# A change to a kernel

A Trainium2 kernel in raw Bass. Each change is traced through the code before it is run; then its result is given, and at the end why.

## The inputs

From the reference program:

~~~python
kernel_name = 'mk_hybrid_d1_jaxref_r8_4f3e2b'
~~~

The reference program's inputs, by name, type and shape:

~~~text
L0_attn_a_x: float32 [2, 1024, 128]
L0_attn_a_Wq1: float32 [128, 128]
L0_attn_a_Wq2: float32 [128, 128]
L0_attn_a_Wk1: float32 [128, 128]
L0_attn_a_Wk2: float32 [128, 128]
L0_attn_a_Wv: float32 [128, 256]
L0_attn_a_Wc: float32 [256, 128]
L0_attn_a_lq1: float32 [16, 8]
L0_attn_a_lk1: float32 [16, 8]
L0_attn_a_lq2: float32 [16, 8]
L0_attn_a_lk2: float32 [16, 8]
L0_attn_b_Wq: float32 [128, 1024]
L0_attn_b_Wk: float32 [128, 1024]
L0_attn_b_Wv: float32 [128, 1024]
L0_attn_b_Wo: float32 [1024, 128]
L0_attn_b_Wa: float32 [128, 16]
L0_attn_b_ba: float32 [16]
L0_ffn_router_w: float32 [8, 128]
L0_ffn_w_gate: float32 [8, 128, 512]
L0_ffn_w_up: float32 [8, 128, 512]
L0_ffn_w_down: float32 [8, 512, 128]
~~~

## The kernel

This version passes the check below. Parts that the changes do not touch are left out, as marked.

~~~python
import math
from contextlib import ExitStack
import concourse.bass as bass
from concourse import mybir
F32 = mybir.dt.float32
BF16 = mybir.dt.bfloat16
U32 = mybir.dt.uint32
ALU = mybir.AluOpType
ACT = mybir.ActivationFunctionType
AX = mybir.AxisListType
P = 128
LAMBDA_INIT = 0.8 - 0.6 * math.exp(-0.3 * (2 - 1))
# ... lines 13 to 18 left out
    def __init__(self, eng, sem, base=0):
        self.eng, self.sem, self.n, self.base = eng, sem, 0, base
# ... lines 21 to 32 left out
        last = nc.vector.max(top[:, t, :], lg[:, t, :])
    chain.link(last)
    for t in tiles:
        last = nc.vector.max_index(tid[:, t, :], top[:, t, :], lg[:, t, :])
    chain.link(last)
def mark_experts(nc, chain, route, first, n):
    E = Router.E
    tid, tidf, OH, M, ioe = (route[k] for k in ("tid", "tidf", "OH", "M", "ioe"))
    ts = slice(first, first + n)
    chain.link(nc.vector.tensor_copy(tidf[:, ts], tid[:, ts, 0:2]))
    for k in range(2):
        last = nc.vector.tensor_tensor(OH[:, k, ts], ioe[:].unsqueeze(1).to_broadcast([P, n, E]),
                                       tidf[:, ts, k].unsqueeze(2).to_broadcast([P, n, E]), ALU.is_equal)
# ... lines 46 to 48 left out
    NB, NTOK, D, H, HS = 2, 1024, 128, 16, 8
    NT = NB * NTOK // P
# ... lines 51 to 60 left out
    E = Router.E
    with ExitStack() as ctx:
        def sb(name, shape, dt=F32):
            return ctx.enter_context(nc.sbuf_tensor(name, shape, dt))
        def sem(name):
            return nc.alloc_semaphore(name)
        NQ = 3
        half = NQ * 2 * NTOK // 2
# ... lines 69 to 73 left out
        QS, KS = (W3[:, i * half:(i + 1) * half].bitcast(BF16).rearrange("p (s h n) -> p s h n", s=NQ, h=2)
                  for i in range(2))
# ... lines 76 to 92 left out
        XNT, W, WVC = behind[:, 0:NTOK * NB], behind[:, 2048:2560].rearrange("p (i n) -> p i n", i=4), behind[:, 2560:2816]
        WCX = sb("WCX", [P, 2, P + E])
        LX, RWC, sdev = route["LX"], route["RWC"], norm["sd"]
# ... lines 96 to 232 left out
                    def turned_copy(q):
                        act.wait_ge(xt_done, q + 1)
                        nc.scalar.activation(XNT[:, q * 512:(q + 1) * 512], tp[:, q % 2, :], ACT.Copy).then_inc(xt_copied, 1)
# ... lines 236 to 280 left out
                    def reciprocal(b):
                        dve.wait_ge(ln_sd, b + 1)
                        chain.link(nc.vector.reciprocal(rstd[:, BT * b:BT * b + BT], sdev[:, BT * b:BT * b + BT]))
# ... lines 284 to 917 left out
    E, TOPK, FF = 8, 2, 512
    NT = 16
    SLOTS = NT * TOPK + E - 1
def load_experts(nc, sp, W3, io, loaded):
    E, FF = Router.E, Router.FF
# ... lines 923 to 928 left out
def moe(nc, tag, X, W3, ident, scratch, norm, route, statistics_done, deviations_done, experts_loaded, loads, store=None, follow=None):
    E, FF, NT, SLOTS = Router.E, Router.FF, Router.NT, Router.SLOTS
    FK = FF // P
    NTOK, ROWS = NT * P, 2 * NT * P
    NQ, TQ = 4, 4
    XD, YD = scratch["xn"], scratch["yd"]
# ... lines 935 to 938 left out
    with ExitStack() as ctx:
        def sb(name, shape, dt=F32):
            return ctx.enter_context(nc.sbuf_tensor(f"{tag}_{name}", shape, dt))
        def ps(name, shape):
            return ctx.enter_context(nc.psum_tensor(f"{tag}_{name}", shape, F32))
        def sems(names):
            return [nc.alloc_semaphore(f"{tag}_{name}") for name in names.split()]
        stats, mv, sd, rstd, shift = norm["stats"], norm["mv"], norm["sd"], sb("rstd", [P, NT]), sb("shift", [P, NT])
        XN = sb("XN", [P, NT, P])
        ones, tri = route["ones"], route["tri"]
        ones_f, iot, iop = sb("ones_f", [P, E]), sb("iot", [P, NT]), sb("iop", [P, 1])
        ios, spare = sb("ios", [1, SLOTS]), sb("spare", [P, SLOTS])
        slot_no, lane_no = sb("slot_no", [P, SLOTS, PI], BF16), sb("lane_no", [P, P, PI], BF16)
# ... lines 952 to 958 stand in the diff
        posi, sloti, placei = (sb(k, [P, 2 * NT], U32) for k in ("posi", "sloti", "placei"))
        slotb, placeb = (sb(k, [P, PC, PI], BF16) for k in ("slotb", "placeb"))
        marks, place_oh = sb("marks", [P, PC, 3, SLOTS, PI], BF16), sb("place_oh", [P, PC, P, PI], BF16)
        sover, sef, etab = sb("sover", [1, SLOTS, E]), sb("sef", [1, SLOTS]), sb("etab", [1, SLOTS], U32)
# ... lines 963 to 967 left out
        GB = sb("GB", [P, NQ, 2, TQ, P]) if follow is None else follow["GB"]
# ... lines 969 to 978 left out
        w_copied, xt_done, xt_copied, g_done, u_done, silu_done, h_ready, y_done, y_copied = sems(
            "w_copied xt_done xt_copied g_done u_done silu_done h_ready y_done y_copied")
        gathered = [sems(f"gathered{q}0 gathered{q}1") for q in range(NQ)] if follow is None else follow["gathered"]
        weighted, first_added, summed = sems("weighted first_added summed")
# ... lines 983 to 985 left out
        def quarter(q):
            return slice(TQ * q, TQ * q + TQ)
# ... lines 988 to 993 left out
        with nc.Block() as block:
            @block.sync
            def _(sp):
                for q in range(NQ):
                    sp.wait_ge(xn_ready, TQ * q + TQ)
# ... lines 999 to 1005 stand in the diff
                    for q in range(NQ):
                        sp.wait_ge(summed, q + 1)
# ... lines 1008 to 1033 left out
                    nc.gpsimd.tensor_copy(follow["WAX"][:, 16:], route["RWC"][:])
# ... lines 1035 to 1108 left out
                def unread_products(count):
                    for _ in range(count):
                        nc.tensor.transpose(UP[:, 1, 0:P], ident[:], ident[:])
# ... lines 1112 to 1115 left out
            def _(act):
# ... lines 1117 to 1120 left out
                act.wait_ge(shift_ready, 1)
                for t in range(NT):
                    nc.scalar.activation(XN[:, t, :], X[:, t, :], ACT.Identity, scale=rstd[:, t:t + 1],
                                         bias=shift[:, t:t + 1]).then_inc(xn_ready, 1)
# ... lines 1125 to 1131 stand in the diff
                def silu(s):
                    act.wait_ge(g_done, s + 1)
                    nc.scalar.activation(gs[:, s % 2], GP[:, s % 2], ACT.Silu).then_inc(silu_done, 1)
# ... lines 1135 to 1152 left out
                def weigh(q):
                    act.wait_ge(gathered[q][1], 16)
                    for t in range(TQ):
                        nc.scalar.activation(GB[:, q, 1, t], GB[:, q, 1, t], ACT.Copy,
                                             scale=wts[:, 1, TQ * q + t:TQ * q + t + 1]).then_inc(weighted, 1)
# ... lines 1158 to 1161 left out
                else:
                    for c in range(2):
# ... lines 1164 to 1169 stand in the diff
            def _(dve):
                chain = Chain(dve, step_done)
# ... lines 1172 to 1253 left out
                for q in range(NQ if follow is None else 0):
# ... lines 1255 to 1260 left out
                    dve.wait_ge(weighted, TQ * q + TQ)
                    dve.wait_ge(first_added, q + 1)
                    nc.vector.tensor_tensor(X[:, quarter(q), :], X[:, quarter(q), :], GB[:, q, 1], ALU.add)\
                      .then_inc(summed, 1)
def decay_attention(nc, X, ident, weights, LR, norm, route, front):
# ... lines 1266 to 1272 stand in the diff
        def sb(name, shape, dt=F32):
            return ctx.enter_context(nc.sbuf_tensor("d_" + name, shape, dt))
        def sem(name):
            return nc.alloc_semaphore("d_" + name)
        WQ, WK, WV, WOX, w_loaded = weights
        E = Router.E
        LX, lg = route["LX"], route["lg"]
        triu = sb("triu", [P, P])
        gate_d = sb("gate", [P, 4])
        LTS = sb("LTS", [P, 2, P])
        LQ = sb("LQ", [P, 2, H, P])
        ones = sb("ones", [P, P])
        la, L, nL, eL, wk = (sb(n, [P, NT, H]) for n in ("la", "L", "nL", "eL", "wk"))
        dec = sb("dec", [P, NT, HP])
        S = sb("S", [P, HP, 2, VW])
        V1 = sb("V1", [P, 2, H, VW])
        xc = sb("xc", [P, 2, P])
        etmp = sb("etmp", [P, 4, 512])
        enegs = sb("enegs", [P, 2, 512])
        Kn = sb("Kn", [P, 2, H * DH])
        QT = sb("QT", [P, 2, HP, P])
        KT = sb("KT", [P, 2, HP, P])
        KS = sb("KS", [P, 2, H * DH])
        SD = sb("SD", [P, HP, 2, VW])
        DM = sb("DM", [P, 4, 2, 2, P])
# ... lines 1298 to 1311 stand in the diff
        def psum(name, shape):
            return ctx.enter_context(nc.psum_tensor("d_" + name, shape, F32))
        PA, AT = psum("PA", [P, 2, 512]), psum("AT", [P, 2, 512])
        OI, OX = psum("OI", [P, 512]), psum("OX", [P, 512])
        TR, SU = psum("TR", [P, 4, P]), psum("SU", [P, 512])
# ... lines 1317 to 1319 left out
                 "sd_done", "supd_done", "masked", "stats_done", "moments_done")
        (xc_ready, proj_done, elu_done, v_done, exp_done, yt_done, yt_copied, kt_done,
# ... lines 1322 to 1336 stand in the diff
        (const_d, ez_ready, lz_ready, la_ready, l_done, rem_ready, l_ready, e_ready,
         lt_done, lt_copied, lt_stored, nl_ready, cut_ready) = map(
            sem, ("const", "ez_ready", "lz_ready", "la_ready", "l_done",
                  "rem_ready", "l_ready", "e_ready", "lt_done", "lt_copied", "lt_stored", "nl_ready", "cut_ready"))
        (weighted, first_added, summed, front_step, moments_ready, dev_ready, scale_ready, rows_ready, rows_turned,
# ... lines 1342 to 1347 stand in the diff
            nc.gpsimd.wait_ge(const_d, 2)
            nc.gpsimd.affine_select(out=triu[:], in_=triu[:], compare_op=ALU.is_ge, fill=0.0, base=0,
                                    pattern=[[1, P]], channel_multiplier=-1).then_inc(const_d, 1)
            nc.gpsimd.memset(V1[:, :, :, DH:VW], 1.0).then_inc(const_d, 1)
            nc.gpsimd.memset(S[:], 0.0).then_inc(const_d, 1)
# ... lines 1353 to 1370 stand in the diff
                                 LR[t, lo:].rearrange("h n -> (h n)").partition_broadcast(P)).then_inc(lq_loaded[t % 2], 16)
            @block.tensor
            def _(pe):
# ... lines 1374 to 1392 left out
                def keys_turn(n, b, c):
                    if c:
                        pe.wait_ge(kt_copied, n * 2 + 1)
                    else:
                        pe.wait_ge(elu_done, n * 4 + 2)
                        if from_(n, 2):
                            pe.wait_ge(yt_copied, (n - 1) * 2)
                        elif n == 1:
                            pe.wait_ge(v_done, 2)
                    for j in range(4):
                        hp = 4 * c + j
# ... lines 1404 to 1450 stand in the diff
                        hp = 4 * c + j
                        last = nc.tensor.transpose(TR[:, j], YN[:, hp * P:(hp + 1) * P], ident[:])
# ... lines 1453 to 1486 left out
                def across_chunks(t, b, i):
# ... lines 1488 to 1491 left out
                    for j in range(2):
                        hp = 2 * i + j
                        last = nc.tensor.matmul(OX[:, 2 * j * VW:2 * (j + 1) * VW], QT[:, b, hp, :],
# ... lines 1495 to 1500 stand in the diff
                        for q0 in (0, 64):
                            last = nc.tensor.matmul(OI[q0:q0 + 64, j * VW:(j + 1) * VW],
# ... lines 1503 to 1533 left out
                def step(t, b, last=False):
# ... lines 1535 to 1552 left out
                    slot(t, b, 3, last)
                    if last:
# ... lines 1555 to 1562 stand in the diff
                def first_queries(c):
                    for j in range(4):
                        hp = 4 * c + j
                        last = nc.tensor.matmul(PA[:, c, j * P:(j + 1) * P], WQ[:, hp * P:(hp + 1) * P], xc[:, 0],
                                                start=True, stop=True)
                    last.then_inc(proj_done, 1)
# ... lines 1569 to 1601 stand in the diff
                pe.wait_ge(z_taken, 1)
                pe.wait_ge(v_done, 2)
# ... lines 1604 to 1614 left out
            def _(act):
                def exp_(n, k, j, done=None):
                    act.wait_ge(proj_done, n * 6 + (j + 1) if done is None else done)
                    if from_(n, 1):
                        act.wait_ge(elu_done, n * 4 + (k - 3))
                    if n * 4 + k >= 2:
                        act.wait_ge(exp_done, n * 4 + k - 1)
                    nc.scalar.activation(enegs[:, k % 2], PA[:, j % 2], ACT.Relu, scale=-1.0).then_inc(neg_done, 1)
                    act.wait_ge(neg_done, n * 4 + (k + 1))
                    nc.scalar.activation(etmp[:, k], enegs[:, k % 2], ACT.Exp, scale=-1.0).then_inc(exp_done, 1)
# ... lines 1625 to 1631 left out
                def kt_copy(n, b, c):
                    act.wait_ge(kt_done, n * 2 + (c + 1))
                    if from_(n, 2):
                        act.wait_ge(at_done, (n - 1) * 4)
                    nc.scalar.activation(KT[:, b, 4 * c:4 * c + 4], TR[:], ACT.Copy).then_inc(kt_copied, 1)
                def yt_copy(t, c):
                    act.wait_ge(yt_done, t * 2 + (c + 1))
                    if from_(t, 1):
# ... lines 1640 to 1646 stand in the diff
                    for j in range(4):
                        h = 4 * i + j
                        last = nc.scalar.activation(DM[:, i, j % 2, j // 2], LQ[:, b, h], ACT.Exp, bias=nL[:, t, h:h + 1])
                    last.then_inc(expd_done, 1)
                def weigh_results(q):
                    act.wait_ge(gathered[q][1], 16)
                    for t in range(TQ):
                        nc.scalar.activation(GB[:, q, 1, t], GB[:, q, 1, t], ACT.Copy,
                                             scale=wts[:, 1, TQ * q + t:TQ * q + t + 1]).then_inc(weighted, 1)
# ... lines 1656 to 1699 stand in the diff
                    exp_decay(t, b, 2)
# ... lines 1701 to 1705 left out
                    exp_decay(t, b, 3)
                    if not last:
                        for c in range(2):
# ... lines 1709 to 1735 stand in the diff
                step(NT - 1, (NT - 1) % 2, last=True)
# ... lines 1737 to 1741 left out
                nc.scalar.activation(norm["sd"][:, 0:NT - 2], norm["mv"][:, 0:NT - 2, 1], ACT.Sqrt, bias=norm["eps"][:])
            @block.gpsimd
            def _(pool):
# ... lines 1745 to 1757 stand in the diff
                    nc.gpsimd.affine_select(out=DM[:, i].rearrange("p a r n -> p (a r) n"),
                                            in_=DM[:, i].rearrange("p a r n -> p (a r) n"),
# ... lines 1760 to 1783 left out
                def step(t, b, last=False, copy=True):
                    first = isinstance(t, int) and t == 0
                    mask(t, 1)
                    if not first:
                        divide(t - 1, 1 - b)
# ... lines 1789 to 1816 stand in the diff
                step(1, 1)
                over_pairs(pool, 2, NT - 2, step)
# ... lines 1819 to 1821 left out
            def _(dve):
# ... lines 1823 to 1884 left out
                def add_out(t):
# ... lines 1886 to 1892 left out
                    nc.vector.tensor_tensor(xs, xs, out[:, 0:D], ALU.add).then_inc(x_added, 1)
                def statistics(t):
                    dve.wait_ge(x_added, t + 1)
                    nc.vector.bn_stats(norm["stats"][:, t], X[:, t]).then_inc(stats_done, 1)
                choices = Chain(dve, best_d)
# ... lines 1898 to 1912 stand in the diff
                        last = nc.vector.bn_stats(stats[:, t], X[:, t])
                    fronts.link(last)
# ... lines 1915 to 1973 stand in the diff
                def moments(t):
                    dve.wait_ge(stats_done, t + 1)
                    nc.vector.bn_aggr(norm["mv"][:, t], norm["stats"][:, t]).then_inc(moments_done, 1)
# ... lines 1977 to 1983 stand in the diff
                        statistics(t - 2)
                    if not first:
# ... lines 1986 to 1991 left out
                        update(t, 0)
# ... lines 1993 to 1999 stand in the diff
                        elu_queries(n, nb)
# ... lines 2001 to 2006 left out
                        last_outputs(t, b, 1)
# ... lines 2008 to 2014 stand in the diff
                    dve.wait_ge(proj_done, 3 if c == 0 else 6)
                    nc.vector.tensor_copy(V1[:, 0, 8 * c:8 * c + 8, 0:DH],
# ... lines 2017 to 2041 stand in the diff
                step(NT - 1, (NT - 1) % 2, last=True)
                statistics(NT - 2)
# ... lines 2044 to 2050 left out
def program(nc, io, out, upto="all"):
    NT = 16
    with ExitStack() as ctx:
        X = ctx.enter_context(nc.sbuf_tensor("X", [P, NT, P], F32))
        W3 = ctx.enter_context(nc.sbuf_tensor("W3", [P, 3 * Router.E * Router.FF], F32))
        experts_loaded = ctx.enter_context(nc.semaphore("experts_loaded"))
        ident = ctx.enter_context(nc.sbuf_tensor("ident", [P, P], F32))
# ... lines 2058 to 2060 left out
        norm = {n: ctx.enter_context(nc.sbuf_tensor("norm_" + n, shape, F32)) for n, shape in
# ... lines 2062 to 2093 left out
        WAX, ba = (between.enter_context(nc.sbuf_tensor("d_" + n, [P, k], F32)) for n, k in
                   (("WAX", 16 + Router.E), ("ba", 16)))
        XNT = between.enter_context(nc.sbuf_tensor("d_XNT", [P, NT * P], F32))
# ... lines 2097 to 2099 left out
        GB = W3[:, 0:n].rearrange("p (q k t d) -> p q k t d", q=4, k=2, t=4)
        XN = W3[:, n:n + NT * P].rearrange("p (t d) -> p t d", d=P)
# ... lines 2102 to 2151 left out
~~~

## The check

Each version is built for the chip and then run in the instruction-level simulator with its race detector on. The run must end, and the outputs must be finite and agree with the reference within bounds. A version can fail by a data race, a semaphore race, a deadlock, NaN or inf, wrong values, a read of memory that it has not written, or a refusal by the build. The simulator fills memory that was never written with NaN and refuses most reads of bytes that still belong to an earlier tile.

## Change 1, to the kernel above

~~~diff
--- before.py
+++ after.py
@@ -952,7 +952,7 @@
         tile_no = sb("tile_no", [P, 2, 2, PI], BF16)
         top, OH, M = route["top"], route["OH"], route["M"]
         far, far_exp, far_sum = (sb(k, [P, NT]) for k in ("far", "far_exp", "far_sum"))
-        unread = sb("unread", [P, 1])
+        unread = sb("unread", [P, 2])
         wts = sb("wts", [P, 2, NT]) if follow is None else follow["wts"]
         over, pos, sel = sb("over", [P, E, NT]), sb("pos", [P, NT, E]), sb("sel", [P, 2, NT, E])
         tiles, ends, base = (sb(k, [P, E]) for k in ("tiles", "ends", "base"))
@@ -999,7 +999,7 @@
                     sp.dma_start(XD[q * TQ * P:(q + 1) * TQ * P, :].rearrange("(t p) d -> p t d", p=P), XN[:, quarter(q), :])\
                       .then_inc(xn_stored, 16)
                 if follow is not None:
-                    sp.wait_ge(xt_done, SLOTS)
+                    sp.wait_ge(xt_done, SLOTS - 12)
                     follow["load_first"](sp)
                 results_in(sp, 0)
                 if store is not None:
@@ -1125,7 +1125,7 @@
                 act.wait_ge(far_ready, 1)
                 nc.scalar.activation(far_exp[:], far[:], ACT.Exp).then_inc(far_exp_ready, 1)
                 act.wait_ge(far_exp_ready, 1)
-                nc.scalar.activation(unread[:], far_exp[:, 0:1], ACT.Silu)
+                nc.scalar.activation(unread[:, 0:1], far_exp[:, 0:1], ACT.Silu)
                 def x_copy(s):
                     act.wait_ge(xt_done, s + 1)
                     nc.scalar.activation(xt[:, s % 2], XT[:, 0:P], ACT.Copy).then_inc(xt_copied, 1)
@@ -1164,6 +1164,7 @@
                         act.wait_ge(wo_turned, c + 1)
                         nc.scalar.activation(YTS[:, c * TQ * P:(c + 1) * TQ * P], UP[:, c], ACT.Copy).then_inc(wo_copied, 1)
                     results_in(act, 1)
+                    nc.scalar.activation(unread[:, 1:2], far_exp[:, 0:1], ACT.Sqrt)
                     act.wait_ge(wor_done, 1)
                     nc.scalar.activation(follow["WOX"][:, :, P:], UP[:, 0, 0:8 * E].rearrange("p (k e) -> p k e", e=E), ACT.Copy)
             @block.vector
@@ -1266,7 +1267,7 @@
     NQ, TQ = 4, 4
     XNT, GB, gathered, wts, WAX, ba, XN = (front[k] for k in ("XNT", "GB", "gathered", "wts", "WAX", "ba", "XN"))
     NT, CPS, D, H, DH = 16, 8, 128, 16, 64
-    HP, HG = H // 2, 4
+    HP, HG = H // 2, 8
     VW = DH + 1
     EPS = 1e-6
     with ExitStack() as ctx:
@@ -1298,14 +1299,12 @@
         WB = sb("WB", [P, 2, 2, 2, P])
         ox = sb("ox", [P, 4, VW])
         O = sb("O", [P, 2, H, VW])
-        zz, mz, ez, lz, rem = (sb(n, [P, CPS, H]) for n in ("zz", "mz", "ez", "lz", "rem"))
-        rstd, gone = sb("rstd", [P, NT]), sb("gone", [P, 1])
+        zz, mz, ez, lz, rem = (sb(n, [P, NT, H]) for n in ("zz", "mz", "ez", "lz", "rem"))
+        rstd, shift, gone = sb("rstd", [P, NT]), sb("shift", [P, NT]), sb("gone", [P, 1])
         sd, mv, stats = norm["sd"], norm["mv"], norm["stats"]
         HE = H + E
         def quarter(q):
             return slice(TQ * q, TQ * q + TQ)
-        def half(h):
-            return slice(CPS * h, CPS * h + CPS)
         rd = sb("rd", [P, H])
         YN = sb("YN", [P, H * DH])
         YTS = sb("YTS", [P, HP, P])
@@ -1322,15 +1321,13 @@
          kt_copied, at_done, expd_done, neg_done, w_done, inter_done, intra_done,
          ox_ready, comb_done, rd_step, rd_ready, yn_done, wo_done, x_added, su_done, ks_done,
          sd_done, supd_done, masked, stats_done, moments_done) = map(sem, names)
-        TRF = TR[:].rearrange("p j n -> p (j n)")
-        ROWS_TURNED = (AT[:, 0], AT[:, 1], TRF, TRF)
-        ZP, LP, LTP = (OX[:], TRF), (SU[:], TRF), (AT[:, 0], TRF)
-        LTOT = [bank[:, CPS * H:2 * CPS * H] for bank in LP]
+        ROWS_TURNED = (AT[:, 0], AT[:, 1], AT[:, 0], AT[:, 1])
+        ZP, LP, LTOT, LTP = OX, SU[:, 0:NT * H], SU[:, NT * H:2 * NT * H], AT[:, 0]
         LAST_TURNED = (TR[:].rearrange("p j n -> p (j n)"), PA[:, 1])
         LAST_OUT, LAST_YTS = PA[:, 0], KT[:, NT % 2]
         last_yn, last_turned, last_copied, last_out = map(sem, ("last_yn", "last_turned", "last_copied", "last_out"))
-        LR0 = AT[:, 1]
-        laB = KS[:, 1, 0:HG * P].rearrange("p (h n) -> p h n", n=P)
+        LR0 = (AT[:, 1], OI[:])
+        laB = KS[:, 1].rearrange("p (h n) -> p h n", n=P)
         first_values = (SU[:], TR[:].rearrange("p j n -> p (j n)"))
         lq_loaded = [sem(f"lq_loaded{b}") for b in range(2)]
         lab_ready, rows_done, best_d = map(sem, ("lab_ready", "rows_done", "best"))
@@ -1342,6 +1339,8 @@
          turned_copied, z_done, z_step, z_taken, mz_ready) = map(
             sem, ("weighted", "first_added", "summed", "front_step", "moments_ready", "dev_ready", "scale_ready", "rows_ready",
                   "rows_turned", "turned_copied", "z_done", "z_step", "z_taken", "mz_ready"))
+        last_rows, last_turned_copied, second_added, shift_ready = map(
+            sem, ("last_rows", "last_turned_copied", "second_added", "shift_ready"))
         def constants():
             nc.gpsimd.memset(ones[:], 1.0).then_inc(const_d, 1)
             nc.gpsimd.memset(triu[:], 1.0).then_inc(const_d, 1)
@@ -1353,18 +1352,13 @@
         with nc.Block() as block:
             @block.sync
             def _(sp):
-                def store_rows(h):
-                    sp.wait_ge(lt_copied, h + 1)
-                    sp.dma_start(LR.rearrange("(g t) h n -> (t h) g n", g=2)[:, h], LTS[:, h]).then_inc(lt_stored, 16)
-                    sp.wait_ge(lt_stored, 16 * (h + 1))
-                store_rows(0)
+                sp.wait_ge(lt_copied, 1)
+                sp.dma_start(LR.rearrange("(g t) h n -> (t h) g n", g=2), LTS[:]).then_inc(lt_stored, 16)
+                sp.wait_ge(lt_stored, 16)
                 for t in range(NT):
                     if t >= 2:
                         sp.wait_ge(expd_done, (t - 1) * 4)
-                    if t == CPS:
-                        store_rows(1)
                     if t in (10, 11, 12, 13):
-                        sp.wait_ge(rows_turned, NQ)
                         front["load_again"](sp, t - 10)
                     lo = HG if t == 0 else 0
                     sp.dma_start(LQ[:, t % 2, lo:].rearrange("p h n -> p (h n)"),
@@ -1404,47 +1398,43 @@
                         last = nc.tensor.transpose(TR[:, j], Kn[:, b, hp * P:(hp + 1) * P], ident[:])
                     last.then_inc(kt_done, 1)
                 def rows_turn(q):
+                    if q >= 2:
+                        pe.wait_ge(turned_copied, q - 1)
                     for j in range(TQ):
-                        pe.wait_ge(rows_ready, TQ * q + j + 1)
+                        if q < NQ - 1:
+                            pe.wait_ge(rows_ready, TQ * q + j + 1)
+                        else:
+                            pe.wait_ge(last_rows, j + 1)
                         last = nc.tensor.transpose(ROWS_TURNED[q][:, j * P:(j + 1) * P], XN[:, TQ * q + j, :], ident[:])
                     last.then_inc(rows_turned, 1)
                 def decay_logits(q):
-                    pe.wait_ge(turned_copied, q + 1)
+                    if q < NQ - 1:
+                        pe.wait_ge(turned_copied, q + 1)
+                    else:
+                        pe.wait_ge(last_turned_copied, 1)
                     for t in range(TQ * q, TQ * q + TQ):
-                        col = t % CPS * HE
-                        last = nc.tensor.matmul(ZP[q // 2][:, col:col + HE], XNT[:, t * P:(t + 1) * P], WAX[:],
+                        last = nc.tensor.matmul(ZP[:, t * HE:(t + 1) * HE], XNT[:, t * P:(t + 1) * P], WAX[:],
                                                 start=True, stop=True)
-                    if q % 2:
+                    if q == NQ - 1:
                         last.then_inc(z_done, 1)
-                def decays_summed(h):
-                    pe.wait_ge(la_ready, h + 1)
-                    laf = la[:, half(h)].rearrange("p t h -> p (t h)")
-                    nc.tensor.matmul(LP[h][:, 0:CPS * H], triu[:], laf, start=True, stop=True)
-                    nc.tensor.matmul(LTOT[h], ones[:], laf, start=True, stop=True).then_inc(l_done, 1)
-                def rows_of_decays(h):
-                    pe.wait_ge(l_ready, h + 1)
-                    nc.tensor.transpose(LTP[h][:, 0:P], L[:, half(h)].rearrange("p t h -> p (t h)"), ident[:])\
-                      .then_inc(lt_done, 1)
-                def second_half(t):
-                    pe.wait_ge(kt_copied, (t + 1) * 2 + 2)
-                    if t == 2:
-                        rows_turn(2)
-                    elif t == 3:
-                        rows_turn(3)
-                    elif t == 4:
-                        decay_logits(2)
-                        decay_logits(3)
-                    elif t == 5:
-                        decays_summed(1)
-                    else:
-                        rows_of_decays(1)
-                TR_TAKEN = {2: (turned_copied, 3), 3: (turned_copied, 4), 4: (z_taken, 2), 5: (e_ready, 8), 6: (lt_copied, 2)}
+                def rows_of_first(g):
+                    for h in range(4):
+                        last = nc.tensor.matmul(LR0[g][:, h * P:(h + 1) * P], laB[:, 4 * g + h], triu[:], start=True, stop=True)
+                    last.then_inc(rows_done, 1)
+                def decays_summed():
+                    laf = la[:].rearrange("p t h -> p (t h)")
+                    nc.tensor.matmul(LP, triu[:], laf, start=True, stop=True)
+                    nc.tensor.matmul(LTOT, ones[:], laf, start=True, stop=True).then_inc(l_done, 1)
+                def rows_of_decays():
+                    pe.wait_ge(l_ready, 1)
+                    for g in range(2):
+                        last = nc.tensor.transpose(LTP[:, g * P:(g + 1) * P],
+                                                   L[:, CPS * g:CPS * g + CPS].rearrange("p t h -> p (t h)"), ident[:])
+                    last.then_inc(lt_done, 1)
                 def outputs_turn(t, c):
                     if c:
                         pe.wait_ge(yt_copied, t * 2 + 1)
                     else:
-                        if t in TR_TAKEN:
-                            pe.wait_ge(*TR_TAKEN[t])
                         pe.wait_ge(yn_done, t + 1)
                         pe.wait_ge(kt_copied, t * 2 + 4 if not isinstance(t, int) or t < NT - 1 else 2 * NT)
                     for j in range(4):
@@ -1495,6 +1485,8 @@
                                                 S[:, hp].rearrange("p h v -> p (h v)"), start=True, stop=True)
                     last.then_inc(inter_done, 1)
                 def within_chunk(t, b, i):
+                    if t == 0 and i == 0:
+                        pe.wait_ge(expd_done, 2)
                     pe.wait_ge(w_done, t * 4 + (i + 1))
                     for j in range(4):
                         h = 4 * i + j
@@ -1555,8 +1547,6 @@
                         last_turn(0)
                     if not first:
                         project_out(t - 1, t * 2 + (0 if last else 1))
-                    if 2 <= t <= 6:
-                        second_half(t)
                 def first_values_of(c):
                     nc.tensor.matmul(first_values[c], xc[:, 0], WV[:, c * 512:(c + 1) * 512], start=True, stop=True)\
                       .then_inc(proj_done, 1)
@@ -1569,33 +1559,48 @@
                 def unread_products(count):
                     for _ in range(count):
                         nc.tensor.transpose(OI[:, 0:P], ident[:], ident[:])
+                def first_keys_turn(c):
+                    pe.wait_ge(elu_done, c + 1)
+                    if c:
+                        pe.wait_ge(kt_copied, 1)
+                    for j in range(4):
+                        hp = 4 * c + j
+                        last = nc.tensor.transpose(TR[:, j], Kn[:, 0, hp * P:(hp + 1) * P], ident[:])
+                    last.then_inc(kt_done, 1)
                 unread_products(12)
                 pe.wait_ge(weighted, TQ)
-                unread_products(20)
+                unread_products(18)
                 rows_turn(0)
-                unread_products(6)
-                decay_logits(0)
+                unread_products(4)
                 pe.wait_ge(w_loaded, 16 * 3)
                 keys(0, 0)
                 first_values_of(0)
                 rows_turn(1)
-                keys_turn(0, 0, 0)
+                decay_logits(0)
                 decay_logits(1)
-                keys_turn(0, 0, 1)
-                for c in range(2):
-                    pe.wait_ge(elu_done, c + 1)
-                    first_queries(c)
+                unread_products(4)
+                rows_turn(2)
+                decay_logits(2)
+                unread_products(6)
+                first_keys_turn(0)
+                first_queries(0)
+                first_keys_turn(1)
+                rows_turn(3)
+                pe.wait_ge(elu_done, 2)
+                first_queries(1)
+                decay_logits(3)
                 pe.wait_ge(kt_copied, 2)
                 first_values_of(1)
+                unread_products(6)
                 pe.wait_ge(const_d, 5)
                 pe.wait_ge(lab_ready, 1)
-                pe.wait_ge(turned_copied, 2)
-                for h in range(HG):
-                    last = nc.tensor.matmul(LR0[:, h * P:(h + 1) * P], laB[:, h], triu[:], start=True, stop=True)
-                last.then_inc(rows_done, 1)
+                pe.wait_ge(last_turned_copied, 1)
+                rows_of_first(0)
                 pe.wait_ge(v_done, 1)
-                decays_summed(0)
-                rows_of_decays(0)
+                decays_summed()
+                pe.wait_ge(lab_ready, 2)
+                rows_of_first(1)
+                rows_of_decays()
                 pe.wait_ge(lt_copied, 1)
                 pe.wait_ge(expd_done, 1)
                 scores(0, 0, 0)
@@ -1640,7 +1645,7 @@
                         act.wait_ge(wo_done, t)
                     nc.scalar.activation(YTS[:, 4 * c:4 * c + 4], TR[:], ACT.Copy).then_inc(yt_copied, 1)
                 def exp_decay(t, b, i):
-                    if i == (1 if isinstance(t, int) and t == 0 else 0):
+                    if i == (2 if t == 0 else 0):
                         act.wait_ge(lq_loaded[b], 16 * (t // 2 + 1))
                     if from_(t, 1):
                         act.wait_ge(w_done, (t - 1) * 4 + (i + 1))
@@ -1656,44 +1661,48 @@
                 def deviations(n, ts, ready):
                     act.wait_ge(moments_ready, ready)
                     nc.scalar.activation(sd[:, ts], mv[:, ts, 1], ACT.Sqrt, bias=norm["eps"][:]).then_inc(dev_ready, 1)
+                def rows(q):
+                    act.wait_ge(shift_ready, q + 1)
+                    for t in range(TQ * q, TQ * q + TQ):
+                        nc.scalar.activation(XN[:, t], X[:, t], ACT.Identity, scale=rstd[:, t:t + 1],
+                                             bias=shift[:, t:t + 1]).then_inc(rows_ready, 1)
                 def turned_copy(q):
                     act.wait_ge(rows_turned, q + 1)
                     nc.scalar.activation(XNT[:, q * TQ * P:(q + 1) * TQ * P], ROWS_TURNED[q], ACT.Copy)\
                       .then_inc(turned_copied, 1)
-                def decays(h):
-                    act.wait_ge(mz_ready, h + 1)
-                    if h == 0:
-                        act.wait_ge(const_d, 1)
+                def first_exp(k):
+                    act.wait_ge(neg_done, k + 1)
+                    nc.scalar.activation(etmp[:, k], enegs[:, k % 2], ACT.Exp).then_inc(exp_done, 1)
+                def first_kt_copy(c):
+                    act.wait_ge(kt_done, c + 1)
+                    nc.scalar.activation(KT[:, 0, 4 * c:4 * c + 4], TR[:], ACT.Copy).then_inc(kt_copied, 1)
+                def decays():
+                    act.wait_ge(mz_ready, 1)
+                    act.wait_ge(const_d, 1)
                     nc.scalar.activation(ez[:], mz[:], ACT.Exp).then_inc(ez_ready, 1)
-                    act.wait_ge(ez_ready, h + 1)
+                    act.wait_ge(ez_ready, 1)
                     nc.scalar.activation(lz[:], ez[:], ACT.Ln, bias=ones[:, 0:1]).then_inc(lz_ready, 1)
-                def factors(h):
-                    act.wait_ge(rem_ready, h + 1)
-                    nc.scalar.activation(eL[:, half(h)], L[:, half(h)], ACT.Exp).then_inc(e_ready, 1)
-                    nc.scalar.activation(wk[:, half(h)], rem[:], ACT.Exp).then_inc(e_ready, 1)
-                    tp = LTOT[h].rearrange("p (t k h) -> p t k h", t=CPS, h=2)
+                def first_exp_decay(g):
+                    act.wait_ge(rows_done, g + 1)
+                    act.wait_ge(nl_ready, 1)
+                    for j in range(4):
+                        h = 4 * g + j
+                        last = nc.scalar.activation(DM[:, g, j % 2, j // 2], LR0[g][:, j * P:(j + 1) * P], ACT.Exp,
+                                                    bias=nL[:, 0, h:h + 1])
+                    last.then_inc(expd_done, 1)
+                def factors():
+                    act.wait_ge(rem_ready, 1)
+                    nc.scalar.activation(eL[:], L[:], ACT.Exp).then_inc(e_ready, 1)
+                    tp = LTOT.rearrange("p (t k h) -> p t k h", t=NT, h=2)
                     for r in range(2):
                         q = slice(64 * r, 64 * r + 64)
-                        nc.scalar.activation(dec[q, half(h)], tp[q, :, :, r], ACT.Exp).then_inc(e_ready, 1)
-                def second_half(t):
-                    if t == 0:
-                        weigh_results(2)
-                        weigh_results(3)
-                    elif t == 2:
-                        deviations(2, half(1), 4)
-                    elif t == 3:
-                        turned_copy(2)
-                    elif t == 4:
-                        turned_copy(3)
-                    elif t == 5:
-                        decays(1)
-                    elif t == 6:
-                        factors(1)
+                        nc.scalar.activation(dec[q], tp[q, :, :, r], ACT.Exp).then_inc(e_ready, 1)
+                    nc.scalar.activation(wk[:], rem[:], ACT.Exp).then_inc(e_ready, 1)
                 def step(t, b, last=False):
                     first = isinstance(t, int) and t == 0
                     n, nb = t + 1, 1 - b
-                    exp_decay(t, b, 1)
-                    second_half(t)
+                    if not first:
+                        exp_decay(t, b, 1)
                     if not last:
                         exp_(n, 0, 0)
                         exp_(n, 1, 1)
@@ -1709,27 +1718,31 @@
                             kt_copy(n, nb, c)
                             exp_(n, 2 + c, 4 + c)
                         exp_decay(n, nb, 0)
-                nc.scalar.activation(gone[:], ident[:, 0:1], ACT.Sqrt)
                 weigh_results(0)
+                weigh_results(1)
+                weigh_results(2)
                 deviations(0, quarter(0), 1)
-                weigh_results(1)
+                weigh_results(3)
+                rows(0)
                 turned_copy(0)
                 deviations(1, quarter(1), 2)
+                rows(1)
+                deviations(2, quarter(2), 3)
+                turned_copy(1)
+                rows(2)
+                turned_copy(2)
+                deviations(3, quarter(3), 4)
                 nc.scalar.activation(gone[:], ident[:, 0:1], ACT.Exp)
-                exp_(0, 0, 0)
-                exp_(0, 1, 1)
-                turned_copy(1)
-                kt_copy(0, 0, 0)
-                kt_copy(0, 0, 1)
-                decays(0)
-                exp_(0, 2, 4, done=4)
-                exp_(0, 3, 5, done=5)
-                act.wait_ge(rows_done, 1)
-                act.wait_ge(nl_ready, 1)
-                for j in range(4):
-                    last = nc.scalar.activation(DM[:, 0, j % 2, j // 2], LR0[:, j * P:(j + 1) * P], ACT.Exp, bias=nL[:, 0, j:j + 1])
-                last.then_inc(expd_done, 1)
-                factors(0)
+                first_exp(0)
+                first_exp(1)
+                first_kt_copy(0)
+                first_kt_copy(1)
+                first_exp(2)
+                first_exp(3)
+                decays()
+                first_exp_decay(0)
+                factors()
+                first_exp_decay(1)
                 step(0, 0)
                 step(1, 1)
                 over_pairs(act, 2, NT - 1, step)
@@ -1745,13 +1758,20 @@
                 def x_copy(n, b):
                     if from_(n, 2):
                         pool.wait_ge(proj_done, (n - 1) * 6)
-                    pool.wait_ge(turned_copied, n // TQ + 1)
+                    if n // TQ < NQ - 1:
+                        pool.wait_ge(turned_copied, n // TQ + 1)
+                    else:
+                        pool.wait_ge(last_turned_copied, 1)
                     nc.gpsimd.tensor_copy(xc[:, b], XNT[:, bass.ds(n * P, P)]).then_inc(xc_ready, 1)
-                def rows(q, ready):
-                    pool.wait_ge(scale_ready, ready)
-                    for t in range(TQ * q, TQ * q + TQ):
+                def add_second(q):
+                    pool.wait_ge(weighted, TQ * q + TQ)
+                    nc.gpsimd.tensor_tensor(X[:, quarter(q), :], X[:, quarter(q), :], GB[:, q, 1], ALU.add)\
+                      .then_inc(second_added, 1)
+                def last_quarter():
+                    pool.wait_ge(scale_ready, NQ)
+                    for t in range(NT - TQ, NT):
                         nc.gpsimd.tensor_scalar(XN[:, t], X[:, t], mv[:, t, 0:1], rstd[:, t:t + 1], ALU.subtract, ALU.mult)\
-                          .then_inc(rows_ready, 1)
+                          .then_inc(last_rows, 1)
                 def mask(t, i):
                     pool.wait_ge(expd_done, t * 4 + (i + 1))
                     nc.gpsimd.tensor_tensor(gate_d[:, i:i + 1], ident[:, 0:1], ident[:, 0:1], ALU.add)
@@ -1789,28 +1809,23 @@
                     if not last:
                         state_decayed(t, 1)
                     mask(t, 2)
-                    if t == 2:
-                        rows(2, 3)
-                    if t == CPS - 1:
-                        pool.wait_ge(cut_ready, 4)
                     if t < NT - 2:
                         keys_decayed(t + 1, 1 - b)
                     mask(t, 3)
                     if t < NT - 2:
                         state_decayed(t + 1, 0)
-                    if t == 2:
-                        rows(3, 3)
                     if copy:
                         x_copy(t + 2, b)
                     if not last:
                         mask(t + 1, 0)
                 constants()
-                rows(0, 1)
+                for q in range(1, NQ):
+                    add_second(q)
                 x_copy(0, 0)
-                rows(1, 2)
                 x_copy(1, 1)
+                last_quarter()
                 mask(0, 0)
-                pool.wait_ge(cut_ready, 2)
+                pool.wait_ge(cut_ready, 4)
                 state_decayed(0, 0)
                 keys_decayed(0, 0)
                 step(0, 0)
@@ -1898,15 +1913,20 @@
                 fronts = Chain(dve, front_step)
                 def add_results(q):
                     dve.wait_ge(gathered[q][0], 16)
+                    if q:
+                        dve.wait_ge(second_added, q)
                     for t in range(TQ * q, TQ * q + TQ):
                         last = nc.vector.scalar_tensor_tensor(out=X[:, t, :], in0=GB[:, q, 0, t % TQ],
                                                               scalar=wts[:, 0, t:t + 1], in1=X[:, t, :], op0=ALU.mult,
                                                               op1=ALU.add)
-                    last.then_inc(first_added, 1)
-                    dve.wait_ge(weighted, TQ * q + TQ)
-                    dve.wait_ge(first_added, q + 1)
-                    nc.vector.tensor_tensor(X[:, quarter(q), :], X[:, quarter(q), :], GB[:, q, 1], ALU.add)\
-                      .then_inc(summed, 1)
+                    if q:
+                        last.then_inc(summed, 1)
+                    else:
+                        last.then_inc(first_added, 1)
+                        dve.wait_ge(weighted, TQ)
+                        dve.wait_ge(first_added, 1)
+                        nc.vector.tensor_tensor(X[:, quarter(q), :], X[:, quarter(q), :], GB[:, q, 1], ALU.add)\
+                          .then_inc(summed, 1)
                 def row_moments(q):
                     dve.wait_ge(summed, q + 1)
                     for t in range(TQ * q, TQ * q + TQ):
@@ -1915,59 +1935,56 @@
                     for t in range(TQ * q, TQ * q + TQ):
                         last = nc.vector.bn_aggr(mv[:, t], stats[:, t])
                     last.then_inc(moments_ready, 1)
-                def row_scales(ts, ready):
-                    dve.wait_ge(dev_ready, ready)
-                    nc.vector.reciprocal(rstd[:, ts], sd[:, ts]).then_inc(scale_ready, 1)
-                def decay_terms(h):
-                    zr = ZP[h][:, 0:CPS * HE].rearrange("p (t h) -> p t h", h=HE)
-                    dve.wait_ge(z_done, h + 1)
-                    nc.vector.tensor_tensor(zz[:], zr[:, :, 0:H], ba[:].unsqueeze(1).to_broadcast([P, CPS, H]), ALU.add)\
+                def row_scales(q):
+                    dve.wait_ge(dev_ready, q + 1)
+                    nc.vector.reciprocal(rstd[:, quarter(q)], sd[:, quarter(q)]).then_inc(scale_ready, 1)
+                    if q < NQ - 1:
+                        dve.wait_ge(scale_ready, q + 1)
+                        dve.wait_ge(moments_ready, q + 1)
+                        nc.vector.scalar_tensor_tensor(out=shift[:, quarter(q)], in0=mv[:, quarter(q), 0], scalar=-1.0,
+                                                       in1=rstd[:, quarter(q)], op0=ALU.mult, op1=ALU.mult).then_inc(shift_ready, 1)
+                def first_neg(k):
+                    dve.wait_ge(proj_done, (1, 2, 4, 5)[k])
+                    if k >= 2:
+                        dve.wait_ge(exp_done, k - 1)
+                    nc.vector.tensor_scalar(enegs[:, k % 2], PA[:, k % 2], 0.0, None, ALU.min).then_inc(neg_done, 1)
+                def last_turned_copy():
+                    dve.wait_ge(rows_turned, NQ)
+                    nc.vector.tensor_copy(XNT[:, (NQ - 1) * TQ * P:], ROWS_TURNED[NQ - 1]).then_inc(last_turned_copied, 1)
+                def decay_terms():
+                    zr = ZP[:, 0:NT * HE].rearrange("p (t h) -> p t h", h=HE)
+                    dve.wait_ge(z_done, 1)
+                    nc.vector.tensor_tensor(zz[:], zr[:, :, 0:H], ba[:].unsqueeze(1).to_broadcast([P, NT, H]), ALU.add)\
                       .then_inc(z_step, 1)
-                    nc.vector.tensor_tensor(LX[:, half(h)], zr[:, :, H:], sd[:, half(h)].unsqueeze(2).to_broadcast([P, CPS, E]),
-                                            ALU.mult).then_inc(z_taken, 1)
-                    dve.wait_ge(z_step, h + 1)
+                    dve.wait_ge(z_step, 1)
                     nc.vector.scalar_tensor_tensor(out=mz[:], in0=zz[:], scalar=-1.0, in1=zz[:], op0=ALU.mult, op1=ALU.min)\
                       .then_inc(mz_ready, 1)
-                def decays(h):
-                    dve.wait_ge(lz_ready, h + 1)
-                    nc.vector.scalar_tensor_tensor(out=la[:, half(h)], in0=zz[:], scalar=0.0, in1=lz[:], op0=ALU.min,
+                    nc.vector.tensor_tensor(LX[:], zr[:, :, H:], sd[:].unsqueeze(2).to_broadcast([P, NT, E]), ALU.mult)\
+                      .then_inc(z_taken, 1)
+                def decays():
+                    dve.wait_ge(lz_ready, 1)
+                    nc.vector.scalar_tensor_tensor(out=la[:], in0=zz[:], scalar=0.0, in1=lz[:], op0=ALU.min,
                                                    op1=ALU.subtract).then_inc(la_ready, 1)
-                def sums_of_decays(h):
-                    dve.wait_ge(l_done, h + 1)
-                    sums = LP[h][:, 0:CPS * H].rearrange("p (t h) -> p t h", h=H)
-                    nc.vector.tensor_copy(L[:, half(h)], sums).then_inc(l_ready, 1)
-                    nc.vector.tensor_scalar_mul(nL[:, half(h)], sums, -1.0).then_inc(nl_ready, 1)
-                    dve.wait_ge(l_ready, h + 1)
-                    nc.vector.tensor_tensor(rem[:], LTOT[h].rearrange("p (t h) -> p t h", h=H), L[:, half(h)], ALU.subtract)\
+                def first_logs(g):
+                    nc.vector.tensor_copy(laB[:, 4 * g:4 * g + 4], la[:, 0, 4 * g:4 * g + 4].unsqueeze(2).to_broadcast([P, 4, P]))\
+                      .then_inc(lab_ready, 1)
+                def sums_of_decays():
+                    dve.wait_ge(l_done, 1)
+                    sums = LP.rearrange("p (t h) -> p t h", h=H)
+                    nc.vector.tensor_scalar_mul(nL[:], sums, -1.0).then_inc(nl_ready, 1)
+                    nc.vector.tensor_copy(L[:], sums).then_inc(l_ready, 1)
+                    dve.wait_ge(l_ready, 1)
+                    nc.vector.tensor_tensor(rem[:], LTOT.rearrange("p (t h) -> p t h", h=H), L[:], ALU.subtract)\
                       .then_inc(rem_ready, 1)
-                def rows_copy(h):
-                    dve.wait_ge(lt_done, h + 1)
-                    nc.vector.tensor_copy(LTS[:, h], LTP[h][:, 0:P]).then_inc(lt_copied, 1)
-                def cut(h):
-                    dve.wait_ge(e_ready, 4 * h + 4)
-                    nc.vector.memset(eL[:, CPS * h, :], 0.0).then_inc(cut_ready, 1)
-                    nc.vector.memset(dec[:, CPS * h, :], 0.0).then_inc(cut_ready, 1)
-                    dve.wait_ge(cut_ready, 2 * h + 2)
-                def second_half(t, place):
-                    if (t, place) == (0, 1):
-                        add_results(2)
-                    elif (t, place) == (0, 2):
-                        add_results(3)
-                    elif (t, place) == (1, 0):
-                        row_moments(2)
-                    elif (t, place) == (1, 1):
-                        row_moments(3)
-                    elif (t, place) == (2, 1):
-                        row_scales(half(1), 3)
-                    elif (t, place) == (5, 0):
-                        decay_terms(1)
-                    elif (t, place) == (5, 2):
-                        decays(1)
-                    elif (t, place) == (6, 0):
-                        sums_of_decays(1)
-                    elif (t, place) == (7, 0):
-                        rows_copy(1)
-                        cut(1)
+                def rows_copy():
+                    dve.wait_ge(lt_done, 1)
+                    nc.vector.tensor_copy(LTS[:].rearrange("p g n -> p (g n)"), LTP[:, 0:2 * P]).then_inc(lt_copied, 1)
+                def cut():
+                    dve.wait_ge(e_ready, 3)
+                    for h in range(2):
+                        nc.vector.memset(eL[:, CPS * h, :], 0.0).then_inc(cut_ready, 1)
+                        nc.vector.memset(dec[:, CPS * h, :], 0.0).then_inc(cut_ready, 1)
+                    dve.wait_ge(cut_ready, 4)
                 def choose(t):
                     dve.wait_ge(x_added, t + 1)
                     best_experts(nc, choices, route, (t,))
@@ -1977,7 +1994,6 @@
                 def step(t, b, last=False):
                     first = isinstance(t, int) and t == 0
                     n, nb = t + 1, 1 - b
-                    second_half(t, 0)
                     combine(t, b, 0)
                     weigh(t, 1)
                     if t >= 2:
@@ -1993,7 +2009,6 @@
                     if t >= 2:
                         moments(t - 2)
                         choose(t - 2)
-                    second_half(t, 1)
                     combine(t, b, 2)
                     weigh(t, 3)
                     if not last:
@@ -2008,7 +2023,6 @@
                     else:
                         reciprocals(t, b)
                         weigh(n, 0)
-                    second_half(t, 2)
                     if not first:
                         add_out(t - 1)
                 def first_values_copy(c):
@@ -2017,25 +2031,34 @@
                                           first_values[c].rearrange("p (h v) -> p h v", v=DH)).then_inc(v_done, 1)
                 dve.wait_ge(front["first_loaded"], 16 * 3)
                 fronts.link(nc.vector.tensor_scalar_add(ba[:], ba[:], front["shift"]))
-                for q in range(2):
+                add_results(0)
+                row_moments(0)
+                for q in range(1, NQ):
                     add_results(q)
+                    row_scales(q - 1)
                     row_moments(q)
-                    row_scales(quarter(q), q + 1)
+                first_neg(0)
+                row_scales(NQ - 1)
+                first_neg(1)
                 elu(0, 0, 0, Kn[:, 0, 0:512])
                 elu(0, 1, 1, Kn[:, 0, 512:1024])
-                decay_terms(0)
                 dve.wait_ge(const_d, 4)
                 first_values_copy(0)
-                decays(0)
-                dve.wait_ge(la_ready, 1)
-                nc.vector.tensor_copy(laB, la[:, 0, 0:HG].unsqueeze(2).to_broadcast([P, HG, P])).then_inc(lab_ready, 1)
-                sums_of_decays(0)
+                first_neg(2)
+                last_turned_copy()
+                first_neg(3)
+                decay_terms()
                 elu(0, 2, 4, QT[:, 0, 0:4].rearrange("p k q -> p (k q)"))
-                rows_copy(0)
                 elu(0, 3, 5, QT[:, 0, 4:8].rearrange("p k q -> p (k q)"))
                 first_values_copy(1)
+                decays()
+                dve.wait_ge(la_ready, 1)
+                first_logs(0)
+                first_logs(1)
+                sums_of_decays()
+                rows_copy()
+                cut()
                 weigh(0, 0)
-                cut(0)
                 step(0, 0)
                 step(1, 1)
                 over_pairs(dve, 2, NT - 1, step)
~~~

### Trace

1. Hunks in order.
- `unread` grows to `[P, 2]`.
- The sync wait before `load_first` drops from `SLOTS` to `SLOTS - 12`.
- A Sqrt into `unread[:, 1:2]` follows `results_in(act, 1)`.
- `HG` goes from 4 to 8.
- `zz, mz, ez, lz, rem` become `[P, NT, H]`; `shift` is added and `half` removed.
- The PSUM aliases `ROWS_TURNED`, `ZP`, `LP`, `LTOT`, `LTP` and `LR0` move, and `laB` spans 1024 columns.
- Four semaphores are new.
- Sync makes one `LR` store and loses its wait on `rows_turned`.
- PE, ACT, Pool and DVE do all front work before step 0; `second_half` is gone.

2. `SLOTS` is 16*2+8-1 = 39, so the new wait is `xt_done` 27. `load_first` stands in unseen lines, as does what shares memory with its targets. The printed consumer waits `front["first_loaded"], 16 * 3`. `WAX` and `ba` come from `between`, separate tensors. The place keeps some risk and shows no fault.

3. Additions. ACT weighs quarters 0, 1, 2, 3, so `weighted` reaches 16. Pool `add_second(1)` waits 8, adds into `X` and raises `second_added` to 1; DVE `add_results(1)` waits 1. For q=3 the values are 16 and 3. Quarter 0 stays on DVE behind `weighted` 4 and `first_added` 1. `summed` runs 1 to 4, one per `row_moments`. Both Pool operands lie in SBUF, which GpSimd may access. These writes are ordered.

4. Can the front deadlock? DVE `row_scales(0)` needs `dev_ready` 1, and ACT `deviations(0)` needs `moments_ready` 1, raised before. ACT `rows(0)` needs `shift_ready` 1. `turned_copy(0)` needs PE `rows_turn(0)`, fed by `rows_ready` 4. `deviations(1)` needs moments 2, which DVE raises after `row_scales(0)`. `turned_copy(1)` needs `rows_ready` 8, given by `rows(1)`. `rows(2)` needs shift 3, behind `add_results(3)` and `second_added` 3; Pool gives that before `x_copy`. `deviations(3)` needs moments 4, and `row_scales(3)` follows `first_neg(0)`, which needs only projection 1. No cycle here.

5. Keys and queries. PE raises `proj_done` 1, 2 (keys), 3 (values), 4, 5 (queries), 6. `first_neg` waits `(1, 2, 4, 5)`, matching. `enegs[:, 0]` is rewritten at k=2 after `exp_done` 1, and `enegs[:, 1]` at k=3 after 2. min(x,0) followed by Exp gives the value of exp(-relu(-x)). `first_queries(0)` overwrites `PA[:,0]` after `elu_done` 1, and `first_queries(1)` after 2. `first_neg(2)` precedes `last_turned_copy`; it needs projection 4, which PE raises before `rows_turn(3)`. That transpose waits `last_rows` from Pool, which needs `scale_ready` 4. The chain moves.

6. PSUM reuse.
- `AT[:,0]` takes quarter 0, then quarter 2 behind `turned_copied` 1, then `LTP` after `decay_logits(2)` has waited for 3.
- `AT[:,1]` takes quarter 1, then quarter 3 behind `turned_copied` 2, then `LR0[0]` behind `last_turned_copied` 1.
- `SU` held `first_values[0]`; `decays_summed` follows `v_done` 1.
- `OX` holds 16*24 = 384 columns, inside 512, and PE waits `z_taken` 1 before reusing it. `z_taken` follows the wait on `z_step`, so both reads are over.
- `OI` takes `LR0[1]`; `within_chunk(0, ., 0)` waits `expd_done` 2.
- Scores wait `lt_copied` 1 and `expd_done` 1, covering both `AT` banks.

7. Two matmuls with `start=True` share the `SU` bank. PSUM - Partial Sum Buffer in the Trainium skill says that the flag clears bits, not data, and each output is a single product in its own columns. The values stay.

8. `decays_summed()` no longer waits `la_ready`. PE has waited `lab_ready` 1, and DVE raises that after `dve.wait_ge(la_ready, 1)`. The order is carried over. `laB` needs 8*128 = 1024 columns and `KS[:, 1]` has 1024.

9. Chunk 0. Sync loads `LQ[:, 0, 8:]`; `exp_decay(0, 0, 2)` waits `lq_loaded[0]` 16. Groups 0 and 1 come from `first_exp_decay`, so `expd_done` is 2 before i=2, and the count 4t+i+1 holds. For t=1, i=0 waits `lq_loaded[1]`. The store covers `LTS` whole, and `(t h)` matches the flattened `L` halves.

10. Is the removed sync wait on `rows_turned` still covered? At t=10 sync waits `expd_done` 36. ACT gets there behind `w_done` from DVE, and DVE waited `rows_turned` 4 in `last_turned_copy`. The DVE and Pool reads of `GB` are earlier as well.

11. `factors()` raises `e_ready` for `eL`, two `dec` halves and then `wk`. `cut()` waits 3, enough for its memsets into `eL` and `dec`. Pool then waits `cut_ready` 4 and runs `state_decayed(0, 0)` and `keys_decayed(0, 0)`. Does the latter read `wk[:, 0]`? Its name suggests it, and `cut_ready` now stands for `e_ready` 3, not 4. The old `cut` waited for all four. The body of `keys_decayed`, with any wait of its own on `e_ready`, is left out. An inner wait for 4 would order it; without one this is an unordered write and read. `expd_done` 2 comes after `wk` on ACT but is awaited by Pool only in `mask(0, 1)`, after `keys_decayed(0, 0)`. The printed lines leave this open.

12. Scale and `LX`. `sd` is complete at `dev_ready` 4, before `decay_terms`. `moments(t)` rewrites `mv[:, t]` from step 2 on. Pool reads `mv` columns 12 to 15 in `last_quarter`, whose `last_rows` reach DVE through `rows_turned` 4. `rem` takes one PSUM input and one SBUF input, legal on VectorE.

13. Space grows by 5*8*16*4 = 2560 bytes plus 64 for `shift` per partition. The total cannot be formed from the printed lines.

14. Weighing. The counts, bank reuses and queue orders that are printed close. Open are the wait for `wk` in the unseen `keys_decayed`, the early `load_first` and the space. The riskiest new access is the second row group in `OI`, closed by `pe.wait_ge(expd_done, 2)`. The `cut` wait of 3 fits a version where the keys wait separately for `wk`, so a pass is the slightly better forecast, with a data race on `wk` as the main alternative.

Verdict before the run: it passes the check (chance of passing: 56 in 100).

### Result

The version failed with a data race.

~~~text
RaceCondition: Single-core race (core 0)
READ(d_wk) without proper synchronization with prior op WRITE(d_wk) which is Activation instruction #888, but this READ is only synchronized with Activation instructions through #887.
Prior Instruction I-15096 : ACT Activation out=[dt.float32@d_wk_set:[[256, 128], [1, 256]]] in=[dt.float32@d_rem_set:[[256, 128], [1, 256]], 0, 1, 0] func=ActivationFunctionType.Exp  update:S[d_e_ready]++1
Current Instruction I-16114 :  PL TensorTensor wait:S[d_elu_done]>=2 out=[dt.float32@d_KS_set:[[2048, 128], [1, 1024]]] in=[dt.float32@d_Kn_set:[[2048, 128], [1, 1024]], dt.float32@d_wk_set:[[256, 128], [1, 16], [0, 64]]] op=AluOpType.mult  update:S[d_ks_done]++1
~~~

## Trying a fix

Step 11 found it: ACT #888 is the `wk` Exp, whose `e_ready` increment is the fourth. `cut` waits 3, so `cut_ready` carries ordering only through #887. The Pool TensorTensor reading `d_wk` waits `d_elu_done` 2, not the fourth `e_ready`.

~~~diff
--- before.py
+++ after.py
@@ -1828,4 +1828,5 @@
                 pool.wait_ge(cut_ready, 4)
                 state_decayed(0, 0)
+                pool.wait_ge(e_ready, 4)
                 keys_decayed(0, 0)
                 step(0, 0)
~~~

Count 4 includes the `wk` Exp, so the first Pool read and all later ones on that queue follow it, while `cut` keeps its early wait of 3. The Exp needs only `rem_ready` and work ahead of it on ACT, none of which needs `keys_decayed(0, 0)`, so no cycle appears. No space is added. A second race later in the steps, in the reused banks or the reloads without `rows_turned`, may still have been hidden. Chance of passing: 75 in 100.

The patched version passed the check.

The pass confirms that a Pool wait for `e_ready` 4 orders `wk` before its first reader; the patched version was not run on a chip. It cures the fault and adds no order that the data does not need: `state_decayed(0, 0)` still runs ahead of the wait, and `cut()` keeps its 3. Nothing of the change is given up. Raising the wait in `cut()` to 4 would also serve, but would hold its memsets for `wk`.

## Why change 1 failed

A wait covers only the writes whose increments it requires and what is ordered before those increments. By that wait alone, a second semaphore raised behind it passes on no more of the first counter than that. The rule comes from the message and the code. Before the change `wk` was second of four and `cut(h)` waited `4 * h + 4`, so `cut_ready` covered it. The Trainium skill's "Trainium Architecture — The Big Picture" calls unsynchronized access by independent engines a real hazard, so a chip could form `KS` from unwritten or partly written `wk`.

The trace in hindsight. Step 11 reached the exact pair, then left it open, and step 14 turned it into a pass by assuming that the keys wait separately for `wk`. The printed code pointed the other way. The old `cut(h)` waited for all four increments, although its memsets touch only `eL` and `dec`. The old Pool `step` placed `pool.wait_ge(cut_ready, 4)` immediately before `keys_decayed(t + 1, 1 - b)` at `t == CPS - 1`, with `state_decayed(t + 1, 0)` only later. That made `cut_ready` the likely guard for `wk`. With the body of `keys_decayed` left out, this was strong evidence, not proof. Step 13 also omitted the 4 bytes per partition that `unread` gains. The patched version keeps the early `load_first` wait and the larger tensors, so those two open points did not fail this check.

To carry over. When a change reorders the increments of one counter or lowers a wait on it, list every buffer that the old wait covered, including those passed on through a second semaphore to another engine. For each buffer left out, find what else orders its consumer after the write, such as a wait of the consumer's own.
